# A change to a kernel

A Trainium2 kernel in Tile. Each change is traced through the code before it is run; then its result is given, and at the end why.

## The inputs

The reference program's inputs, by name, type and shape:

~~~text
x: float32 [3125, 256]
src: int32 [50000]
dst: int32 [50000]
edge_attr_2: float32 [50000, 2]
L0_gnn_W_forward: float32 [64, 256]
L0_gnn_W_reverse: float32 [64, 256]
L0_gnn_attn_forward: float32 [1, 4, 64]
L0_mix_Wq: float32 [4, 256, 256]
L0_mix_Wk: float32 [4, 256, 256]
L0_mix_Wv: float32 [4, 256, 256]
L0_mix_Wo: float32 [4, 256, 256]
L0_mix_bo: float32 [4, 256]
L0_mix_ln1_g: float32 [4, 256]
L0_mix_ln1_b: float32 [4, 256]
L0_mix_W1: float32 [4, 256, 1024]
L0_mix_b1: float32 [4, 1024]
L0_mix_W2: float32 [4, 1024, 256]
L0_mix_b2: float32 [4, 256]
L0_mix_ln2_g: float32 [4, 256]
L0_mix_ln2_b: float32 [4, 256]
L0_ffn_gate_w: float32 [256, 8]
L0_ffn_gate_b: float32 [8]
L0_ffn_W1: float32 [8, 256, 512]
L0_ffn_b1: float32 [8, 512]
L0_ffn_W2: float32 [8, 512, 256]
L0_ffn_b2: float32 [8, 256]
L1_gnn_weight: float32 [512, 256]
L1_gnn_bias: float32 [256]
L1_mix_w_qkv: float32 [256, 768]
L1_mix_b_qkv: float32 [768]
L1_mix_kln_g: float32 [32]
L1_mix_kln_b: float32 [32]
L1_mix_vln_g: float32 [32]
L1_mix_vln_b: float32 [32]
L1_mix_w1: float32 [256, 256]
L1_mix_b1: float32 [256]
L1_mix_w2: float32 [256, 256]
L1_mix_b2: float32 [256]
L1_ffn_Wr: float32 [256, 8]
L1_ffn_br: float32 [8]
L1_ffn_W1: float32 [8, 256, 256]
L1_ffn_b1: float32 [8, 256]
L1_ffn_g1: float32 [8, 256]
L1_ffn_be1: float32 [8, 256]
L1_ffn_m1: float32 [8, 256]
L1_ffn_v1: float32 [8, 256]
L1_ffn_W2: float32 [8, 256, 256]
L1_ffn_b2: float32 [8, 256]
L1_ffn_g2: float32 [8, 256]
L1_ffn_be2: float32 [8, 256]
L1_ffn_m2: float32 [8, 256]
L1_ffn_v2: float32 [8, 256]
L1_ffn_Wo: float32 [8, 256, 256]
L1_ffn_bo: float32 [8, 256]
~~~

## The kernel

This version passes the check below. Parts that the changes do not touch are left out, as marked.

~~~python
from contextlib import ExitStack, contextmanager
import concourse.bass as bass
import concourse.tile as tile
from concourse import mybir
from concourse.masks import make_identity
from concourse._compat import with_exitstack
F32 = mybir.dt.float32
I32 = mybir.dt.int32
AF = mybir.ActivationFunctionType
ALU = mybir.AluOpType
AX = mybir.AxisListType
N, E, D = 3125, 50000, 256
P = 125
NT = N // P
ET = E // P
KC = D // 128
# ... lines 17 to 21 left out
NH = 8
DH = D // NH
# ... lines 24 to 46 left out
def bc(ap, axis, n):
    a = ap.unsqueeze(axis)
    shape = list(a.shape)
    shape[axis] = n
    return a.to_broadcast(shape)
Q = 128
LAST = N - (NT - 1) * Q
NPAD = NT * Q
QB = 108
NS = 4 * QB
CH = 16
NCH = NS // CH
C4 = 260
RB, RE = 400, E // 400
SEG = E // 4 + 1
ME = 256
# ... lines 63 to 75 left out
def _windows():
# ... lines 77 to 85 left out
        return next((t for t in range(N) if mean[t] - dev[t] >= k), N - 1)
    wins, a = [], 0
    for b in range(1, QB + 1):
        wide = False
        if b < QB:
            x, y = node(a * Q), min(float(N), node((b + 1) * Q))
            edges = E * ((y / N) ** 0.5 - (x / N) ** 0.5)
# ... lines 93 to 116 left out
    X = pre.tile([Q, NT, D], F32, name="X", tag="X")
# ... lines 118 to 137 left out
def fast_path(ctx: ExitStack, tc: tile.TileContext, i, out, ident, flag, X):
    nc = tc.nc
    const = ctx.enter_context(tc.tile_pool(name="fconst", bufs=1))
    psum = ctx.enter_context(tc.tile_pool(name="fpsum", bufs=1, space=bass.MemoryType.PSUM))
    dram = ctx.enter_context(tc.tile_pool(name="fdram", bufs=1, space=bass.MemoryType.DRAM))
    stat = ctx.enter_context(tc.tile_pool(name="fstat", bufs=3))
    def ps(kind, shape):
        return psum.tile(shape, F32, name=kind, tag=kind, bufs=2)
    iota = const.tile([Q, Q], F32, name="iota", tag="iota")
    nc.gpsimd.iota(iota, pattern=[[1, Q]], base=0, channel_multiplier=0, allow_small_or_imprecise_dtypes=True)
    ones = const.tile([Q, Q], F32, name="ones", tag="ones")
# ... lines 149 to 152 left out
    nc.gpsimd.affine_select(out=earlier, in_=earlier, compare_op=ALU.is_gt, fill=0.0, base=0,
                            pattern=[[1, Q]], channel_multiplier=-1)
# ... lines 155 to 158 left out
    nc.gpsimd.affine_select(out=below, in_=below, compare_op=ALU.is_gt, fill=0.0, base=0,
                            pattern=[[1, NE], [-1, NE]], channel_multiplier=0)
# ... lines 161 to 170 left out
    def col(name, k):
        a = _COLS[name][0] + k
        return cols[:, a:a + 1]
# ... lines 174 to 182 left out
    def rows(t):
        return LAST if t == NT - 1 else Q
# ... lines 185 to 199 left out
        pt = ps("tr", [Q, KC, Q])
# ... lines 201 to 210 left out
    def one_hot(pool, b, n, tag="oh", bufs=2):
        oh = pool.tile([Q, 4, Q], F32, name="oh", tag=tag, bufs=bufs)
# ... lines 213 to 225 left out
    def softmax_of(pool, lg):
        n = lg.shape[1]
        m = pool.tile([Q, n], F32, name="sm_m", tag="sm_m", bufs=2)
        nc.vector.tensor_reduce(m, lg, AX.X, ALU.max)
# ... lines 230 to 232 left out
        nc.vector.tensor_reduce(s, lg, AX.X, ALU.add)
# ... lines 234 to 237 left out
        pt = ps("tr", [NE, n, Q])
# ... lines 239 to 244 left out
            py = ps("acc", [Q, D])
            nc.tensor.matmul(py, cT[:, j, :], bt, start=True, stop=True)
            nc.vector.tensor_tensor(X[:, t0 + j, :], py, X[:, t0 + j, :], ALU.add)
    def add_expert(py, cw, t):
        r = rows(t)
        nc.vector.scalar_tensor_tensor(X[0:r, t, :], py, cw, X[0:r, t, :], op0=ALU.mult, op1=ALU.add)
    slot = const.tile([Q, 2, NT], I32, name="slot", tag="slot")
    gate = const.tile([Q, 2, NT], F32, name="gate", tag="gate")
    used = const.tile([Q, NE], F32, name="used", tag="used")
    nc.gpsimd.iota(used, pattern=[[ST, NE]], base=0, channel_multiplier=0, allow_small_or_imprecise_dtypes=True)
    first = const.tile([Q, NE], F32, name="first", tag="first")
    nc.gpsimd.iota(first, pattern=[[ST, NE]], base=0, channel_multiplier=0, allow_small_or_imprecise_dtypes=True)
# ... lines 257 to 259 left out
    Mall = const.tile([Q, NCH, 4], F32, name="Mall", tag="Mall")
# ... lines 261 to 263 left out
    with ExitStack() as l0:
        wp = l0.enter_context(tc.tile_pool(name="w0", bufs=1))
        g0 = l0.enter_context(tc.tile_pool(name="g0", bufs=1))
        rowQ = g0.tile([Q, QB], I32, name="rowQ", tag="rowQ")
        cnt = g0.tile([Q, QB], F32, name="cnt", tag="cnt")
        mv1, rs1, mv2, rs2 = (g0.tile([Q, NT] + ([2] if k % 2 == 0 else []), F32, name=f"ln{k}", tag=f"ln{k}")
                              for k in range(4))
        nc.vector.memset(mv1, 0.0)
        table = dram.tile([NPAD, 136], F32, name="table", tag="table")
        SEGM = 12 * SEG
        etab = dram.tile([4 * SEGM], F32, name="etab", tag="etab")
        marks = dram.tile([QB * Q + NPAD, 4], F32, name="marks", tag="marks")
        zero = g0.tile([Q, D], F32, name="zero", tag="zero")
# ... lines 277 to 289 stand in the diff
            for c in range(c0, c1):
                held[c] = (e3, srcI, nil, c0 * CH)
        def sort_edges(c0, c1):
            a, z = c0 * CH // 4, c1 * CH // 4
            n, h = z - a, slice(4 * a, 4 * z)
# ... lines 295 to 301 stand in the diff
            nc.vector.scalar_tensor_tensor(own, e3[:, :, 0], -float(NPAD), own, op0=ALU.add, op1=ALU.mult)
            nc.vector.tensor_scalar(src1[:, h], own, float(NPAD), None, op0=ALU.add)
        def quads_of_edges():
            def tmp(name, shape, dt=F32, tag="", p=Q):
                many = {"gt": 3, "acc0": 4, "oh": 2, "vs": 2}.get(tag, 1)
                return g0.tile([p] + shape, dt, name=name, tag=tag, bufs=many)
# ... lines 308 to 329 stand in the diff
            ef = et.rearrange("p j f -> p (j f)")
# ... lines 331 to 345 stand in the diff
            nc.vector.tensor_tensor(up, dF[:, 1:W + 1], dF[:, 0:W], ALU.is_ge)
# ... lines 347 to 352 stand in the diff
                nc.gpsimd.memset(lim[:, 1, q:q + 1], float(z - 1 if z < RB else z))
            low = tmp("low", [NT - 1, SW], tag="oh")
            nc.gpsimd.memset(low, 0.0)
            low0 = tmp("low0", [SEEK[0][1]], tag="acc0")
            nb = tmp("nb", [NT], tag="h3")
            for q, (a, z) in enumerate(SEEK):
                nc.vector.tensor_scalar(low[:, q - 1, 0:z - a] if q else low0, bB[:, a:z], nid[:, q:q + 1], None,
                                        op0=ALU.is_lt)
            nc.vector.tensor_reduce(nb[:, 1:NT], low, AX.X, ALU.add)
            nc.vector.tensor_reduce(nb[:, 0:1], low0, AX.X, ALU.add)
# ... lines 363 to 368 left out
            nc.vector.tensor_reduce(oks[:, 0:1], good, AX.X, ALU.min)
            nc.vector.tensor_scalar(nb, nb, -1.0, 0.0, op0=ALU.add, op1=ALU.max)
            nbI = tmp("nbI", [NT], I32, tag="h5")
            nc.vector.tensor_copy(nbI, nb)
            drow = i["dst"].rearrange("(b j) -> b j", j=RE)
            got = []
            for k, (a, z) in enumerate(((0, 13), (13, 19), (19, NT))):
# ... lines 376 to 389 stand in the diff
            nc.gpsimd.tensor_copy(shift[:, 0:Q - 1], ident[:, 1:Q])
            last = tmp("last", [Q], tag="acc0", p=1)
            nc.gpsimd.memset(last, 0.0)
            nc.gpsimd.memset(last[:, Q - 1:Q], 1.0)
            pn = ps("seg", [Q, NT])
            nc.tensor.matmul(pn, shift, EC[:, 0:NT], start=True, stop=False)
            nc.tensor.matmul(pn, last, EC[0:1, 1:NT + 1], start=False, stop=True)
            mk = tmp("mk", [NT, 4], tag="h7")
            nc.vector.tensor_copy(mk[:, :, 0], nid)
            nc.vector.tensor_copy(mk[:, :, 1], EC[:, 0:NT])
            nc.vector.tensor_copy(mk[:, :, 3], pn)
            deg = tmp("deg", [NT], tag="h2")
            nc.vector.tensor_tensor(deg, mk[:, :, 3], EC[:, 0:NT], ALU.subtract)
# ... lines 403 to 405 left out
            nqI = tmp("nqI", [NT], I32, tag="h5")
            nc.vector.tensor_copy(nqI, deg)
            nc.vector.tensor_scalar(nqI, nqI, 2, None, op0=ALU.logical_shift_right)
            nq = tmp("nq", [NT], tag="h8")
            nc.vector.tensor_copy(nq, nqI)
            pq = ps("seg", [Q, 2, NT])
            nc.tensor.matmul(pq[:, 0, :], earlier, nq, start=True, stop=True)
# ... lines 413 to 421 stand in the diff
            nc.vector.tensor_scalar(nid, nid, float(QB * Q), None, op0=ALU.add)
            nc.vector.tensor_scalar(has, nq, 0.5, None, op0=ALU.is_gt)
            to = tmp("to", [NT], tag="h2")
            nc.vector.tensor_tensor(to, mk[:, :, 2], nid, ALU.subtract)
            nc.vector.tensor_tensor(to, to, has, ALU.mult)
            nc.vector.tensor_tensor(to, to, nid, ALU.add)
            nc.vector.tensor_scalar(to, to, float(QB * Q + NPAD - 1), 0.0, op0=ALU.min, op1=ALU.max)
            toI = tmp("toI", [NT], I32, tag="h5")
            nc.vector.tensor_copy(toI, to)
            for q in range(NT):
                put = nc.gpsimd.indirect_dma_start(
                    out=marks[:, :], out_offset=bass.IndirectOffsetOnAxis(ap=toI[:, q:q + 1], axis=0),
                    in_=mk[:, q, :], in_offset=None)
                tc.add_to_no_dep_group("marks", put.ins)
                tc.declare_no_dep(put.ins, group="marks", reason="no two nodes have the same first quad")
            yield
            mb = tmp("mb", [Q, 4], tag="m0", p=QB)
            nc.sync.dma_start(mb, marks[0:QB * Q, :].rearrange("(b j) c -> b j c", b=QB))
            sc = tmp("sc", [4, Q], tag="m1", p=QB)
            for f in range(4):
                nc.vector.tensor_tensor_scan(sc[:, f, :], mb[:, :, f], mb[:, :, f], 0.0, ALU.max, ALU.max)
            pt = ps("seg", [4, QB])
            nc.tensor.transpose(pt, sc[:, :, Q - 1], ident[0:QB, 0:QB])
            ce = tmp("ce", [QB + 1], tag="acc0", p=4)
            cs = tmp("cs", [QB + 1], tag="acc0", p=4)
            nc.vector.memset(ce[:, 0:1], 0.0)
            nc.vector.tensor_copy(ce[:, 1:QB + 1], pt)
            nc.vector.tensor_tensor_scan(cs, ce, ce, 0.0, ALU.max, ALU.max)
            pt = ps("seg", [QB, 4])
            nc.tensor.transpose(pt, cs[:, 0:QB], ident[0:4, 0:4])
            cr = tmp("cr", [4], tag="h2", p=QB)
# ... lines 453 to 455 left out
            k4 = tmp("k4", [Q], tag="acc0", p=QB)
            nc.gpsimd.iota(k4, pattern=[[1, Q]], base=0, channel_multiplier=Q, allow_small_or_imprecise_dtypes=True)
            fe = tmp("fe", [3, Q], tag="m0", p=QB)
# ... lines 459 to 463 left out
            pt = ps("seg", [Q, 3, QB])
            for f in range(3):
                nc.tensor.transpose(pt[:, f, :], fe[:, f, :], ident[0:QB, 0:QB])
            nc.vector.tensor_copy(cnt, pt[:, 1, :])
            eI = tmp("eI", [2, QB], I32, tag="acc0")
# ... lines 469 to 480 left out
            pe = ps("seg", [Q, 2, QB])
# ... lines 482 to 502 left out
            nc.vector.tensor_reduce(oks[:, 4:5], wide, AX.X, ALU.min)
            rc = tmp("rc", [NC], tag="h5")
            nc.gpsimd.iota(rc, pattern=[[Q, NC]], base=0, channel_multiplier=1, allow_small_or_imprecise_dtypes=True)
# ... lines 506 to 510 left out
            nc.vector.tensor_reduce(ok, oks, AX.X, ALU.min)
            pt = ps("seg", [1, Q])
            nc.tensor.transpose(pt, ok, ident)
            ok1 = tmp("ok1", [1], tag="h7", p=1)
            nc.vector.tensor_reduce(ok1, pt, AX.X, ALU.min)
# ... lines 516 to 518 left out
        with ExitStack() as s:
            tmp = s.enter_context(tc.tile_pool(name="t0", bufs=1))
            quads = quads_of_edges()
            next(quads)
            wcat = tmp.tile([Q, KC, 2, 68], F32, name="wcat", tag="wcat")
            at = tmp.tile([64, 4], F32, name="at", tag="at")
            nc.sync.dma_start(at, i["attnT"])
            pa = ps("seg", [Q, KC, 2, 4])
# ... lines 527 to 533 left out
            for t0, n in TG:
# ... lines 535 to 539 left out
                for j in range(n):
                    x = X[:, t0 + j, :]
                    normed(x, x, mv, rs, j)
                    pt = transposed(x)
                    xt = tmp.tile([Q, KC, Q], F32, name="xt", tag="xt", bufs=3)
                    nc.scalar.copy(xt, pt)
                    pm = ps("mm", [Q, 136])
                    product(pm, [xt[:, k, :] for k in range(KC)],
# ... lines 548 to 554 stand in the diff
            nc.sync.dma_start(tok[e * ST:(e + 1) * ST, :].rearrange("(p r) c -> p r c", p=Q), bc(zero, 1, ST // Q))
            if e == NE - 1:
# ... lines 557 to 565 stand in the diff
            q0, q1 = b0 // 4, b1 // 4
            e3, _, nil, first = held[c]
            m = m2[c % 2]
            for h0 in range(b0, b1, 8):
                gt = gts.pop(h0)
# ... lines 571 to 577 left out
            nc.vector.tensor_tensor(sc, sc, bc(nil[:, b0 - first:b1 - first], 2, 4), ALU.add)
            cm = g0.tile([Q, 4], F32, name="cm", tag="cm", bufs=2)
            nc.vector.tensor_reduce(cm, sc.rearrange("p j h -> p h j"), AX.X, ALU.max)
            yield
            pt = ps("seg", [4, Q])
            nc.tensor.transpose(pt, cm, ident)
            m4 = g0.tile([4, 1], F32, name="m4", tag="m4", bufs=2)
            nc.vector.tensor_reduce(m4, pt, AX.X, ALU.max)
            dg = g0.tile([4, 4], F32, name="dg", tag="dg", bufs=2)
            nc.vector.tensor_scalar(dg, ident[:4, :4], m4, None, op0=ALU.mult)
            yield
            pb = ps("seg", [Q, 4])
            nc.tensor.matmul(pb, ones4, dg, start=True, stop=True)
            R = None
            if c:
                nc.vector.tensor_tensor(Mall[:, c, :], pb, Mall[:, c - 1, :], ALU.max)
                R = g0.tile([Q, 4], F32, name="R", tag="R", bufs=2)
                nc.vector.tensor_tensor(R, Mall[:, c - 1, :], Mall[:, c, :], ALU.subtract)
                nc.scalar.activation(R, R, AF.Exp)
            else:
                nc.vector.tensor_copy(Mall[:, c, :], pb)
            w = g0.tile([Q, CH, 4], F32, name="w", tag="w", bufs=2)
# ... lines 600 to 602 left out
            oh = one_hot(g0, q0, q1 - q0)
            for h0 in range(b0, b1, 8):
                v = g0.tile([Q, 8, C4], F32, name="vals", tag="vals0")
# ... lines 606 to 611 left out
                vs = g0.tile([Q, 2, C4], F32, name="vs", tag="vs", bufs=2)
                nc.vector.tensor_tensor(vs, v4[:, :, 0, :], v4[:, :, 1, :], ALU.add)
# ... lines 614 to 618 left out
                        open_seg[w_] = ps("seg", [Q, C4])
# ... lines 620 to 648 left out
        def fetch(c):
            for h0 in range(c * CH, (c + 1) * CH, 8):
                gt = g0.tile([Q, 8, 136], F32, name="gt", tag="gt", bufs=3)
                _, srcI, _, first = held[c]
                for b in range(h0, h0 + 8):
                    gather(gt[:, b - h0, :], table, srcI, b - first)
                gts[h0] = gt
        big = l0.enter_context(tc.tile_pool(name="big", bufs=1))
        work = l0.enter_context(tc.tile_pool(name="work", bufs=2))
        hT = big.tile([Q, KC, NT, Q], F32, name="hT", tag="hT")
        scale = float(DH) ** -0.25
# ... lines 660 to 671 left out
        def mixer():
            deviations(mv1, rs1, 0, NT)
            begun = None
            for l in range(L):
# ... lines 676 to 708 left out
                def queries(u):
# ... lines 710 to 712 left out
                    pq = ps("mm", [Q, n, D])
# ... lines 714 to 736 left out
                cx = [ps("acc", [Q, D + 1]) for _ in range(2)]
# ... lines 738 to 757 left out
                for a in range(2):
                    cn.append(work.tile([Q, D], F32, name="cn", tag="h", bufs=3))
# ... lines 760 to 764 left out
                for k in range(KC):
                    cT.append(work.tile([Q, 2, Q], F32, name="cT", tag="qT"))
# ... lines 767 to 770 left out
                pc = ps("acc", [Q, 2, Q])
# ... lines 772 to 779 left out
                    pm = ps("acc", [Q, D])
# ... lines 781 to 785 left out
                for u, (t0, n) in enumerate(units):
                    q = qs.pop(u)
                    qT = []
                    for j in range(n):
                        pt = transposed(q[:, j, :])
                        qT.append(work.tile([Q, KC, Q], F32, name="qT", tag="qT"))
# ... lines 792 to 795 left out
                        py = ps("acc", [Q, D])
# ... lines 797 to 809 left out
                for c, (t0, n) in enumerate(chunks):
                    nxt = chunks[c + 1][1] if c + 1 < len(chunks) else 0
                    gT = big.tile([Q, NF, n * Q], F32, name="gT", tag="kv", bufs=2)
                    if l == L - 1:
                        late.insert(0, fold(t0, n))
                    w = width(t0, n)
                    for f in range(NF):
                        pm = ps("mm", [Q, w])
                        product(pm, [w1[:, k, f * 128:(f + 1) * 128] for k in range(KC)],
                                [hT[:, k, t0:t0 + n, :].rearrange("p j c -> p (j c)")[:, 0:w] for k in range(KC)])
                        nc.scalar.activation(gT[:, f, 0:w], pm, AF.Gelu, bias=col("b1", l * NF + f))
                        if f % 2 and f // 2 < nxt:
                            ff.rows(c + 1, f // 2)
                        yield 0.45 * n / NT / NF
                    if c == len(chunks) - 1 and l < L - 1:
                        begun = Keys(l + 1)
                        begun.rows(0)
                    for j in range(n):
                        t = t0 + j
                        r = rows(t)
                        py = ps("acc", [r, D])
# ... lines 831 to 837 left out
                    if l == L - 1:
                        late.append(dispatch(t0, n))
                if l < L - 1:
                    deviations(mv1, rs1, EARLY + 6, 3)
        class Keys:
            def __init__(self, l):
                self.l = l
                self.hn = big.tile([Q, NT, D + 1], F32, name="hn", tag="kv", bufs=2)
                nc.vector.memset(self.hn[:, :, D:D + 1], 1.0)
            def rows(self, t):
                h = self.hn[:, t, 0:D]
                normed(h, X[:, t, :], mv1, rs1, t)
                pt = transposed(h)
                for k in range(KC):
                    nc.scalar.activation(hT[:, k, t, :], pt[:, k, :], AF.Identity,
                                         bias=col("ln1_b", self.l * KC + k), scale=col("ln1_g", self.l * KC + k))
        class Forward:
            def __init__(self, l, chunks, w1, w2, b2):
                self.l, self.chunks, self.b2 = l, chunks, b2
            def rows(self, c, j):
                t, l = self.chunks[c][0] + j, self.l
                h = work.tile([Q, D], F32, name="h2", tag="h", bufs=3)
# ... lines 860 to 879 stand in the diff
        nc.sync.dma_start(wt, i["gate_w"].rearrange("(k p) e -> p k e", p=Q))
        gb = row_load(g0, "gate_b")
        FA = g0.tile([Q, NCH, 4], F32, name="FA", tag="FA")
        def end_of_edges():
            for _ in todo:
                pass
            nc.vector.tensor_tensor(FA, Mall, bc(Mall[:, NCH - 1, :], 1, NCH), ALU.subtract)
            nc.scalar.activation(FA, FA, AF.Exp)
        def fold(t0, n):
            xs = X[:, t0:t0 + n, :]
            x0 = g0.tile([Q, 4, D], F32, name="x0", tag="gt", bufs=3)
# ... lines 891 to 893 left out
            ac = g0.tile([Q, 4, C4], F32, name="ac", tag="gt", bufs=3)
# ... lines 895 to 899 left out
            F = g0.tile([Q, 4, 4], F32, name="F", tag="F", bufs=2)
            for j in range(n):
                nc.vector.tensor_copy(F[:, j, :], FA[:, closed[t0 + j], :])
            den = g0.tile([Q, 4, 4], F32, name="den", tag="den", bufs=2)[:, 0:n]
# ... lines 904 to 911 left out
        def dispatch(t0, n):
# ... lines 913 to 915 left out
            hd = g0.tile([Q, 4, D], F32, name="hd", tag=f"m{t0 // 4 % 2}")
            pg = ps("seg", [Q, n, NE])
# ... lines 918 to 926 left out
            def small(name):
                return g0.tile([Q, 4, NE], F32, name=name, tag=name, bufs=2)[:, 0:n, :]
            lg = small("lg")
            nc.vector.tensor_tensor(lg, pg, bc(gb, 1, n), ALU.add)
            ov = g0.tile([Q, 2, 4, NE, NE], F32, name="over", tag="gt", bufs=3)
# ... lines 932 to 938 left out
            nc.vector.tensor_reduce(took, over, AX.X, ALU.add)
            nc.vector.tensor_scalar(took, took, 1.5, None, op0=ALU.is_lt)
            yield
            if t0 + n == NT:
                nc.gpsimd.affine_select(out=took[:, n - 1, :], in_=took[:, n - 1, :], compare_op=ALU.is_gt, fill=0.0,
                                        base=LAST, pattern=[[0, NE]], channel_multiplier=-1)
            pp = ps("seg", [Q, 2, n, NE])
            nc.tensor.matmul(pp[:, 0], earlier, took, start=True, stop=True)
            nc.tensor.matmul(pp[:, 1], ones, took, start=True, stop=True)
# ... lines 948 to 956 left out
            nc.vector.tensor_reduce(sf[:, 0, :], sel, AX.X, ALU.min)
            nc.vector.tensor_scalar(sf[:, 0, :], sf[:, 0, :], BIG, None, op0=ALU.add)
            nc.vector.tensor_tensor(sel, took, at, ALU.mult)
            nc.vector.tensor_reduce(sf[:, 1, :], sel, AX.X, ALU.max)
            nc.vector.tensor_copy(slot[:, :, t0:t0 + n], sf)
            for j in range(n):
                r = rows(t0 + j)
# ... lines 964 to 970 left out
            softmax_of(g0, lg)
            cw = small("cw")
            nc.vector.tensor_tensor(cw, took, lg, ALU.mult)
            for k in range(2):
                nc.vector.tensor_tensor(sel, at, bc(sf[:, k, :], 2, NE), ALU.is_equal)
# ... lines 976 to 986 stand in the diff
                clear(cleared)
                cleared += 1
            if late:
                for _ in range(2 if len(late) > 1 else 1):
                    with queued():
                        if late and next(late[0], 0) == 0:
                            late.pop(0)
            while due is not None and done >= due:
                with queued():
                    due = next(todo, (0, None))[1]
        for rest in late:
# ... lines 998 to 1001 left out
    lp = ctx.enter_context(tc.tile_pool(name="lp", bufs=1))
    xT = lp.tile([Q, KC, NT, Q], F32, name="xnT", tag="xnT")
    def weights(name, n, k=KC):
        t = lp.tile([Q, k, n], F32, name=f"w_{name}", tag=f"w_{name}")
        nc.sync.dma_start(t, i[name].rearrange("(k p) c -> p k c", p=Q))
        return t
    def layer1_weights():
        w = {}
        w["qkv"] = weights("m_wqkv", 3 * D)
        w["kvb"] = row_load(lp, "kv_b")
        lng = row_load(lp, "kvln_g").rearrange("p (s d) -> p s d", s=2)
        lnb = row_load(lp, "kvln_b").rearrange("p (s d) -> p s d", s=2)
# ... lines 1014 to 1016 left out
        w["gb"] = row_load(lp, "g_bias")
        mb2 = row_load(lp, "m_b2")
        w["br"] = row_load(lp, "br")
# ... lines 1020 to 1022 left out
        w["fbo"] = lp.tile([NE, D], F32, name="fbo", tag="fbo")
        nc.sync.dma_start(w["fbo"], i["f_bo"])
        hm = lp.tile([Q, KC + 1, 2 * NH], F32, name="hm", tag="hm")
        for k in range(KC + 1):
            v = (w["qkv"][:, k, D:3 * D] if k < KC else w["kvb"]).rearrange("p (h d) -> p h d", d=DH)
            nc.vector.tensor_reduce(hm[:, k, :], v, AX.X, ALU.add)
            nc.vector.tensor_scalar(hm[:, k, :], hm[:, k, :], 1.0 / DH, None, op0=ALU.mult)
            nc.vector.tensor_tensor(v, v, bc(hm[:, k, :], 2, DH), ALU.subtract)
        yield w
        nc.vector.tensor_tensor(w["gb"], w["gb"], mb2, ALU.add)
        w["qT"] = lp.tile([Q, KC, D], F32, name="wqT", tag="wqT")
# ... lines 1034 to 1055 left out
    with ExitStack() as l0e:
        ew = l0e.enter_context(tc.tile_pool(name="ew", bufs=2))
# ... lines 1058 to 1063 left out
        be = cols_of("e_b1").rearrange("p (e f) -> p f e", f=HB)
        def table_of_tiles():
            def tmp(name, shape, dt=F32):
                return ew.tile([Q] + shape, dt, name=name, tag=name, bufs=1)
            tiles, ti = tmp("tiles", [NE]), tmp("ti", [NE], I32)
# ... lines 1069 to 1137 left out
        def turned(hr):
# ... lines 1139 to 1142 left out
            hT = ew.tile([Q, KC, ME], F32, name="hTe", tag="hTe")
# ... lines 1144 to 1146 left out
        def tiles_of_experts(k0, k1):
            nonlocal l1w
            loaded = {k: load(k) for k in range(k0, min(k0 + 3, k1))}
            hT = turned(loaded[k0][2])
            for k in range(k0, k1):
                w1, w2, _, b2 = loaded.pop(k)
                gT = ew.tile([Q, HB, ME], F32, name="egT", tag="egT")
                for f in range(HB):
                    pm = ps("mm", [Q, ME])
                    product(pm, [w1[:, c, f * 128:(f + 1) * 128] for c in range(KC)], [hT[:, c, :] for c in range(KC)])
                    nc.scalar.activation(gT[:, f, :], pm, AF.Gelu,
                                         bias=be[:, f, k:k + 1] if k < NE else b1[:, k - NE, f:f + 1])
                if k + 1 < k1:
                    hT = turned(loaded[k + 1][2])
                py = ps("acc", [Q, 2, D])
# ... lines 1162 to 1171 left out
                next(table, None)
                if k >= 9 and k % 3 == 0:
                    l1w = next(ready, l1w)
# ... lines 1175 to 1183 left out
    wk = ctx.enter_context(tc.tile_pool(name="wk", bufs=2))
# ... lines 1185 to 1189 left out
    def norms_of_experts():
        for s in ("1", "2"):
            g = lp.tile([Q, NE * KC], F32, name=f"bn_s{s}", tag=f"bn_s{s}")
            nc.scalar.activation(g, cols_of("f_v" + s), AF.Sqrt, bias=eps3)
            nc.vector.reciprocal(g, g)
            nc.vector.tensor_tensor(g, g, cols_of("f_g" + s), ALU.mult)
            b = lp.tile([Q, NE * KC], F32, name=f"bn_b{s}", tag=f"bn_b{s}")
            nc.vector.tensor_tensor(b, cols_of("f_b" + s), cols_of("f_m" + s), ALU.subtract)
            nc.vector.tensor_tensor(b, b, g, ALU.mult)
            nc.vector.tensor_tensor(b, b, cols_of("f_be" + s), ALU.add)
            bn.append((g, b))
    ENT = [(0, 2), (2, 3)] + [(t, 4) for t in range(5, NT, 4)]
# ... lines 1202 to 1209 stand in the diff
        if g < len(ENT):
            t0, n = ENT[g]
            yes[g] = wk.tile([Q, 8, D], F32, name="ye", tag="gt1", bufs=3)
            for j in range(n):
                r = rows(t0 + j)
# ... lines 1215 to 1218 left out
    def add_y(t):
        g = ENT_OF[t]
        t0, n = ENT[g]
        r = rows(t)
# ... lines 1223 to 1228 left out
        if t == t0 + n - 1:
            a, b, c = (rsx[:, k, t0:t0 + n] for k in range(3))
            nc.scalar.activation(a, mvx[:, t0:t0 + n, 1], AF.Sqrt, bias=eps5)
# ... lines 1232 to 1235 left out
    def norm_y(t):
        xn = wk.tile([Q, D], F32, name="xn", tag="h", bufs=2)
        nc.scalar.activation(xn, X[:, t, :], AF.Identity, scale=rsx[:, 0, t:t + 1], bias=rsx[:, 1, t:t + 1])
        pt = transposed(xn)
        nc.scalar.copy(xT[:, :, t, :], pt)
        nc.scalar.activation(X[:, t, :], X[:, t, :], AF.Identity, scale=rsx[:, 2, t:t + 1], bias=rsx[:, 1, t:t + 1])
    def product_y(t):
# ... lines 1243 to 1245 left out
        py = ps("seg", [Q, D])
        product(py, [xT[:, k, t, :] for k in range(KC)], [l1w["g"][:, KC + k, :] for k in range(KC)])
        nc.scalar.copy(yts[t0][:, t - t0, :], py)
        if t == t0 + n - 1:
            nc.sync.dma_start(xtab[t0 * Q:(t0 + n) * Q, :].rearrange("(t p) c -> p t c", p=Q), yts.pop(t0)[:, 0:n, :])
    def keys_values():
# ... lines 1252 to 1264 stand in the diff
                ks_ = c4("kv").rearrange("p s (h d) -> p s h d", d=DH)
                kv, sq = ks_[:, 0], ks_[:, 1]
                nc.vector.tensor_tensor(kv.rearrange("p h d -> p (h d)"), pm, l1w["kvb"], ALU.add)
                nc.scalar.activation(sq, kv, AF.Square)
                va = wk.tile([Q, 2 * NH], F32, name="va", tag="va")
# ... lines 1270 to 1280 stand in the diff
        sv = lp.tile([Q, 2], F32, name="sumv", tag="sumv")
        cf = l1w["cf"]
        for a in range(2):
            nc.vector.tensor_copy(sv[:, a:a + 1], cx[a][:, Q:Q + 1])
            nc.vector.tensor_tensor(cb[:, a, :], cx[a][:, 0:Q], cf[:, 0, :], ALU.mult)
# ... lines 1286 to 1290 left out
        contexts.append(cb)
# ... lines 1292 to 1299 left out
    kvsteps, due = keys_values(), 0
    for t in range(NT):
# ... lines 1302 to 1306 left out
        while due < 0.75 * t - 0.5:
            next(kvsteps)
            due += 1
    norms_of_experts()
    def mixer1():
# ... lines 1312 to 1319 left out
        wf = lp.tile([Q, KC, D], F32, name="wf", tag="wf")
        bf = lp.tile([Q, KC], F32, name="bf", tag="bf")
        for a in range(KC):
# ... lines 1323 to 1325 left out
            pb = ps("mm", [Q, 1])
            product(pb, [G[:, k, a * Q:(a + 1) * Q] for k in range(KC)], [col("q_b", k) for k in range(KC)])
# ... lines 1328 to 1343 left out
                py = ps("acc", [r, D])
# ... lines 1345 to 1372 left out
    def experts():
        ahead = iter(())
        for m, ts in enumerate(BACK):
            t0, n = ts[-1], len(ts)
            w = width(t0, n)
            if m == 0:
                while not complete.issuperset(ts):
                    yield None
                ahead = route(ts)
# ... lines 1382 to 1388 left out
            ahead, begun = iter(()), False
            for e in range(NE):
                if e >= 3 and nxt and not begun and complete.issuperset(nxt):
                    ahead, begun = route(nxt), True
                h = [xc[:, k, 0:w] for k in range(KC)]
                for s in range(2):
                    hn = c4(f"fh{s}")
                    for a in range(KC):
# ... lines 1397 to 1399 left out
                        nc.scalar.activation(hn[:, a, 0:w], pm, AF.Relu, bias=bn[s][1][:, c:c + 1],
                                             scale=bn[s][0][:, c:c + 1])
# ... lines 1402 to 1408 left out
                    py = ps("acc", [r, D])
# ... lines 1410 to 1414 left out
        py = ps("acc", [Q, D])
        product(py, [xT[:, k, q, :] for k in range(KC)], [l1w["g"][:, k, :] for k in range(KC)])
        o = wk.tile([Q, D], F32, name="o", tag="h", bufs=2)
        nc.scalar.activation(o, ac, AF.Copy, scale=rdeg[:, q:q + 1])
# ... lines 1419 to 1429 left out
    fetched, hot, segs, sums = {}, {}, {}, {}
# ... lines 1431 to 1445 left out
    def sum_group(g):
        with queued():
            oh, gt = hot.pop(g), fetched.pop(g)
# ... lines 1449 to 1453 left out
                    segs[w] = ps("seg", [Q, D])
# ... lines 1455 to 1460 left out
    def to_buckets1(w, sg):
        for q, mask in reversed(shares(w)):
            if q not in sums:
                sums[q] = wk.tile([Q, D], F32, name="sum", tag="sum", bufs=4)
# ... lines 1465 to 1490 left out
def general_path(ctx: ExitStack, tc: tile.TileContext, i, out, x0):
    nc = tc.nc
    const = ctx.enter_context(tc.tile_pool(name="const", bufs=1))
    psum = ctx.enter_context(tc.tile_pool(name="psum", bufs=1, space=bass.MemoryType.PSUM))
    dram = ctx.enter_context(tc.tile_pool(name="dram", bufs=1, space=bass.MemoryType.DRAM))
    def ps(kind, shape):
        bufs = {"tr": 2, "mm": 2, "acc": 2, "eq": 1, "seg": 1}[kind]
        return psum.tile(shape, F32, name=kind, tag=kind, bufs=bufs)
# ... lines 1499 to 1501 left out
    before = const.tile([P, P], F32, name="before", tag="before")
    nc.gpsimd.memset(before, 1.0)
    nc.gpsimd.affine_select(out=before, in_=before, compare_op=ALU.is_gt, fill=0.0, base=0,
                            pattern=[[-1, P]], channel_multiplier=1)
    below = const.tile([P, NE, NE], F32, name="below", tag="below")
    nc.gpsimd.memset(below, 1.0)
    nc.gpsimd.affine_select(out=below, in_=below, compare_op=ALU.is_gt, fill=0.0, base=0,
                            pattern=[[1, NE], [-1, NE]], channel_multiplier=0)
    spare = const.tile([P, 1], F32, name="spare", tag="spare")
    nc.gpsimd.iota(spare, pattern=[[0, 1]], base=N, channel_multiplier=1,
                   allow_small_or_imprecise_dtypes=True)
# ... lines 1513 to 1518 left out
    zero = const.tile([P, C0], F32, name="zero", tag="zero")
# ... lines 1520 to 1522 left out
    def col(name, k):
        a = _COLS[name][0] + k
        return cols[:, a:a + 1]
# ... lines 1526 to 1560 left out
        pt = ps("tr", [128, KC, P])
# ... lines 1562 to 1585 left out
        pg = ps("seg", [P, c])
# ... lines 1587 to 1598 left out
    with ExitStack() as l0:
        X = x0[0:P]
# ... lines 1601 to 1615 left out
        at = wp.tile([64, 4], F32, name="at", tag="at")
        nc.sync.dma_start(at, i["attnT"])
        pa = ps("seg", [128, KC, 2, 4])
# ... lines 1619 to 1651 left out
        pt = ps("seg", [4, P])
# ... lines 1653 to 1657 left out
        pm = ps("seg", [P, 4])
# ... lines 1659 to 1684 left out
        big = l0.enter_context(tc.tile_pool(name="big", bufs=1))
        work = l0.enter_context(tc.tile_pool(name="work", bufs=2))
        hT = big.tile([128, KC, NT, P], F32, name="hT", tag="hT")
        scale = float(DH) ** -0.25
        for l in range(L):
# ... lines 1690 to 1705 left out
            for t in range(NT):
# ... lines 1707 to 1709 left out
                for k in range(KC):
                    nc.scalar.activation(hT[:, k, t, :], pt[:, k, :], AF.Identity,
                                         bias=col("ln1_b", l * KC + k), scale=col("ln1_g", l * KC + k))
# ... lines 1713 to 1727 left out
            cx = [ps("acc", [128, 129]) for _ in range(2)]
# ... lines 1729 to 1752 left out
            for t0 in range(0, NT, 2):
                n = min(2, NT - t0)
                pq = ps("mm", [P, n, D])
# ... lines 1756 to 1774 left out
                    py = ps("acc", [P, D])
# ... lines 1776 to 1786 left out
                        nc.vector.tensor_scalar(hc[:, k, j, :], pt[:, k, :], col("ln2_g", l * KC + k),
                                                col("ln2_b", l * KC + k), op0=ALU.mult, op1=ALU.add)
# ... lines 1789 to 1796 left out
                    py = ps("acc", [P, D])
# ... lines 1798 to 1802 left out
    X = x0[0:P]
# ... lines 1804 to 1840 left out
        pg = ps("seg", [P, NT, NE])
# ... lines 1842 to 1851 left out
            pt = ps("seg", [NE, n, P])
# ... lines 1853 to 1857 left out
                py = ps("acc", [P, D])
# ... lines 1859 to 1863 left out
    with ExitStack() as l0e:
        ep = l0e.enter_context(tc.tile_pool(name="ep", bufs=1))
        ew = l0e.enter_context(tc.tile_pool(name="ew", bufs=2))
# ... lines 1867 to 1870 left out
        of = over.rearrange("p t e f -> p t (e f)")
# ... lines 1872 to 1893 left out
                    py = ps("acc", [P, D])
                    product(py, [gT[:, f, j * P:(j + 1) * P] for f in range(NB)], [w2[:, f, :] for f in range(NB)])
                    add_expert(X, py, cw, t0 + j, e)
    with ExitStack() as l1:
        lp = l1.enter_context(tc.tile_pool(name="lp", bufs=1))
        work = l1.enter_context(tc.tile_pool(name="work1", bufs=2))
# ... lines 1900 to 1932 left out
        cx = [ps("acc", [128, 128]) for _ in range(2)]
        for t in range(NT):
            pm = ps("mm", [P, 2 * D])
            product(pm, [xT[:, k, t, :] for k in range(KC)], [wqkv[:, k, D:3 * D] for k in range(KC)])
            kv = work.tile([P, 2 * NH, DH], F32, name="kv", tag="kv")
# ... lines 1938 to 1981 left out
                py = ps("acc", [P, D])
# ... lines 1983 to 2002 left out
                py = ps("acc", [P, D])
# ... lines 2004 to 2015 left out
    with ExitStack() as l1e:
        ep = l1e.enter_context(tc.tile_pool(name="ep1", bufs=1))
        ew = l1e.enter_context(tc.tile_pool(name="ew1", bufs=2))
# ... lines 2019 to 2032 left out
        for e in range(NE):
# ... lines 2034 to 2038 left out
            for t0, n in CHUNKS:
                h = [xT[:, k, t0:t0 + n, :].rearrange("p j c -> p (j c)") for k in range(KC)]
                for s in range(2):
                    hn = ew.tile([128, KC, n * P], F32, name=f"fh{s}", tag=f"fh{s}")
                    for a in range(KC):
# ... lines 2044 to 2046 left out
                        nc.scalar.activation(hn[:, a, :], pm, AF.Relu, bias=bn[s][1][:, c:c + 1],
                                             scale=bn[s][0][:, c:c + 1])
# ... lines 2049 to 2051 left out
                    py = ps("acc", [P, D])
# ... lines 2053 to 2057 left out
def kernel(**inputs):
# ... lines 2059 to 2076 left out
    rows = {
# ... lines 2078 to 2108 left out
~~~

## The check

Each version is built for the chip and then run in the instruction-level simulator with its race detector on. The run must end, and the outputs must be finite and agree with the reference within bounds. A version can fail by a data race, a semaphore race, a deadlock, NaN or inf, wrong values, a read of memory that it has not written, or a refusal by the build. The simulator fills memory that was never written with NaN and refuses most reads of bytes that still belong to an earlier tile. Tile gives a tile its slot at its first write; tiles of one tag take their slots in the order in which the code first writes them, while other ready work may be reordered; a deadlock over slots is found when the kernel is built. The race detector takes semaphore waits and drains, with what follows from them, as order. Queue order serves between TensorE's matmuls and transposes, except in the row-tile case below; on another engine it does not order a compute instruction's write after an earlier compute instruction's read, whatever the distance. It also counts as data races, when nothing orders them, two engines on one PSUM bank and 32-partition quadrant, reads included; two matmuls from different row tiles of one tiling mode into one bank and quadrant; and two Pool instructions in which different Q7 cores both read or both write the same 16 partitions, the cores being counted from each operand's start partition. A wait on an engine's compute instruction covers its earlier compute instructions. Most reads of SBUF or PSUM bytes last written under another tensor's name are refused, padding included.

## Change 1, to the kernel above

~~~diff
--- before.py
+++ after.py
@@ -277,13 +277,14 @@
         nc.vector.memset(zero, 0.0)
         oks = const.tile([Q, 8], F32, name="oks", tag="oks")
         nc.vector.memset(oks, 1.0)
-        READ = [(0, 3)] + [(c, c + 4) for c in range(3, NCH, 4)]
+        READ = [(0, 3), (3, 9), (9, 18), (18, NCH)]
+        FIRST = 0.085
         held = {}
         def read_edges(c0, c1):
             rows12 = etab.rearrange("(r c) -> r c", c=12)
-            es = g0.tile([Q, CH, 12], F32, name="es", tag="es", bufs=2)
-            srcI = g0.tile([Q, 4 * CH], I32, name="srcI", tag="srcI", bufs=2)
-            nil = g0.tile([Q, 4 * CH], F32, name="nil", tag="nil", bufs=2)
+            es = g0.tile([Q, 9 * CH // 4, 12], F32, name="es", tag="es", bufs=2)
+            srcI = g0.tile([Q, 9 * CH], I32, name="srcI", tag="srcI", bufs=2)
+            nil = g0.tile([Q, 9 * CH], F32, name="nil", tag="nil", bufs=2)
             for b in range(c0 * CH // 4, c1 * CH // 4):
                 gather(es[:, b - c0 * CH // 4, :], rows12, rowQ, b)
             e3 = es.rearrange("p b (j f) -> p (b j) f", f=3)
@@ -295,7 +296,7 @@
             e3, srcI, nil, _ = held[c0]
             e3 = e3[:, 0:4 * n, :]
             nc.vector.tensor_copy(srcI[:, 0:4 * n], e3[:, :, 0])
-            own = g0.tile([Q, CH, 4], F32, name="own", tag="own")[:, 0:n, :]
+            own = g0.tile([Q, 9 * CH // 4, 4], F32, name="own", tag="own")[:, 0:n, :]
             nc.vector.tensor_tensor(own, bc(cnt[:, a:z], 2, 4), bc(iota[:, 0:4], 1, n), ALU.is_gt)
             own = own.rearrange("p b j -> p (b j)")
             nc.vector.tensor_scalar(nil[:, 0:4 * n], own, -1.0, 1e30, op0=ALU.add, op1=ALU.mult)
@@ -308,22 +309,16 @@
             P1 = Q - 3
             W = E // P1
             bI = tmp("bI", [RB], I32, tag="m0", p=1)
-            nc.sync.dma_start(bI, i["dst"].rearrange("(o b j) -> o b j", o=1, j=RE)[:, :, 0])
+            nc.scalar.dma_start(bI, i["dst"].rearrange("(o b j) -> o b j", o=1, j=RE)[:, :, 0])
             dI = tmp("dI", [W + 1], I32, tag="gt", p=P1)
             nc.gpsimd.memset(dI[:, W:W + 1], NPAD)
             d2 = i["dst"].rearrange("(p j) -> p j", p=P1)
-            nc.sync.dma_start(dI[:, 0:W], d2)
-            nc.sync.dma_start(dI[0:P1 - 1, W:W + 1], d2[1:P1, 0:1])
+            nc.scalar.dma_start(dI[:, 0:W], d2)
+            nc.scalar.dma_start(dI[0:P1 - 1, W:W + 1], d2[1:P1, 0:1])
             sI = tmp("sI", [W], I32, tag="gt", p=P1)
             nc.scalar.dma_start(sI, i["src"].rearrange("(p j) -> p j", p=P1))
             at2 = tmp("at2", [W, 2], tag="gt", p=P1)
             nc.scalar.dma_start(at2, i["edge_attr_2"].rearrange("(p j) w -> p j w", p=P1))
-            bF = tmp("bF", [RB], tag="vs", p=1)
-            nc.vector.tensor_copy(bF, bI)
-            pb = ps("seg", [Q, RB])
-            nc.tensor.matmul(pb, ones[0:1, :], bF, start=True, stop=True)
-            bB = tmp("bB", [RB], tag="m0")
-            nc.vector.tensor_copy(bB, pb)
             et = tmp("et", [W, 3], tag="m1", p=P1)
             nc.gpsimd.tensor_copy(et[:, :, 0], sI)
             nc.gpsimd.tensor_copy(et[:, :, 1:3], at2)
@@ -331,15 +326,21 @@
             for k in range(4):
                 a = k * SEGM
                 if k:
-                    nc.scalar.dma_start(etab[a:a + 3 * W - 3 * k].rearrange("(p j) -> p j", p=1), ef[0:1, 3 * k:3 * W])
+                    nc.gpsimd.dma_start(etab[a:a + 3 * W - 3 * k].rearrange("(p j) -> p j", p=1), ef[0:1, 3 * k:3 * W])
                     a += 3 * W - 3 * k
                 q = 1 if k else 0
-                nc.scalar.dma_start(etab[a:a + 3 * W * (P1 - q)].rearrange("(p j) -> p j", j=3 * W), ef[q:P1, :])
+                nc.gpsimd.dma_start(etab[a:a + 3 * W * (P1 - q)].rearrange("(p j) -> p j", j=3 * W), ef[q:P1, :])
                 a += 3 * W * (P1 - q)
-                nc.scalar.dma_start(etab[a:(k + 1) * SEGM].rearrange("(p j) -> p j", p=1), zero[0:1, 0:(k + 1) * SEGM - a])
-            nc.scalar.dma_start(marks[0:QB * Q, :].rearrange("(p a r) c -> p a (r c)", p=QB, a=2),
+                nc.gpsimd.dma_start(etab[a:(k + 1) * SEGM].rearrange("(p j) -> p j", p=1), zero[0:1, 0:(k + 1) * SEGM - a])
+            nc.gpsimd.dma_start(marks[0:QB * Q, :].rearrange("(p a r) c -> p a (r c)", p=QB, a=2),
                                 bc(zero[0:QB, :], 1, 2))
             yield
+            bF = tmp("bF", [RB], tag="vs", p=1)
+            nc.vector.tensor_copy(bF, bI)
+            pb = ps("seg", [Q, RB])
+            nc.tensor.matmul(pb, ones[0:1, :], bF, start=True, stop=True)
+            bB = tmp("bB", [RB], tag="m0")
+            nc.vector.tensor_copy(bB, pb)
             dF = tmp("dF", [W + 1], tag="gt", p=P1)
             nc.vector.tensor_copy(dF, dI)
             up = tmp("up", [W], tag="gt", p=P1)
@@ -347,6 +348,8 @@
             nc.vector.tensor_reduce(oks[0:P1, 1:2], up, AX.X, ALU.min)
             nid = tmp("nid", [NT], tag="h1")
             nc.gpsimd.iota(nid, pattern=[[Q, NT]], base=0, channel_multiplier=1, allow_small_or_imprecise_dtypes=True)
+            nidI = tmp("nidI", [NT], I32, tag="h11")
+            nc.gpsimd.iota(nidI, pattern=[[Q, NT]], base=0, channel_multiplier=1)
             lim = tmp("lim", [2, NT], tag="h2")
             for q, (a, z) in enumerate(SEEK):
                 nc.gpsimd.memset(lim[:, 0, q:q + 1], float(a))
@@ -376,14 +379,14 @@
                 g = tmp("got", [z - a, RE], I32, tag="gt" if k else "vals0")
                 for q in range(a, z):
                     gather(g[:, q - a, :], drow, nbI, q)
-                    got.append(g[:, q - a, :])
+                got.append((a, g))
             yield
             EC = tmp("EC", [NT + 1], tag="h6")
             nc.gpsimd.memset(EC[:, NT:NT + 1], float(E))
-            for q in range(NT):
-                gf = tmp("gf", [RE], tag="oh")
-                nc.vector.tensor_scalar(gf, got[q], nid[:, q:q + 1], None, op0=ALU.is_lt)
-                nc.vector.tensor_reduce(EC[:, q:q + 1], gf, AX.X, ALU.add)
+            for a, g in got:
+                z = a + g.shape[1]
+                nc.vector.tensor_tensor(g, g, bc(nidI[:, a:z], 2, RE), ALU.is_lt)
+                nc.vector.tensor_reduce(EC[:, a:z], g, AX.X, ALU.add)
             nc.vector.scalar_tensor_tensor(EC[:, 0:NT], nb, float(RE), EC[:, 0:NT], op0=ALU.mult, op1=ALU.add)
             shift = tmp("shift", [Q], tag="acc0")
             nc.gpsimd.memset(shift, 0.0)
@@ -413,9 +416,7 @@
             nc.tensor.matmul(pq[:, 1, :], ones, nq, start=True, stop=True)
             tot = tmp("tot", [NT + 1], tag="h9")
             nc.vector.memset(tot[:, 0:1], 0.0)
-            nc.vector.tensor_copy(tot[:, 1:NT + 1], pq[:, 1, :])
-            for q in range(1, NT):
-                nc.vector.tensor_tensor(tot[:, q + 1:q + 2], tot[:, q:q + 1], tot[:, q + 1:q + 2], ALU.add)
+            nc.vector.tensor_tensor_scan(tot[:, 1:NT + 1], ones[:, 0:NT], pq[:, 1, :], 0.0, ALU.mult, ALU.add)
             nc.vector.tensor_tensor(mk[:, :, 2], pq[:, 0, :], tot[:, 0:NT], ALU.add)
             nc.vector.tensor_scalar(oks[:, 2:3], tot[:, NT:NT + 1], float(QB * Q), None, op0=ALU.is_le)
             has = tmp("has", [NT], tag="h10")
@@ -548,7 +549,6 @@
                             [wcat[:, k].rearrange("p a b -> p (a b)") for k in range(KC)])
                     nc.scalar.copy(tb[:, j, :], pm)
                 nc.sync.dma_start(table[t0 * Q:(t0 + n) * Q, :].rearrange("(t p) c -> p t c", p=Q), tb[:, 0:n, :])
-                next(quads, None)
         def clear(e):
             with queued():
                 nc.vector.memset(zero, 0.0)
@@ -557,9 +557,7 @@
                 nc.sync.dma_start(xtab[NPAD:NPAD + 1, :], zero[0:1, :])
                 a = (MT - 4) * ME
                 nc.sync.dma_start(yex[a:MT * ME, :].rearrange("(p r) c -> p r c", p=Q), bc(zero, 1, 4 * ME // Q))
-        m2 = [g0.tile([Q, CH, 69], F32, name=f"m{k}", tag=f"m{k}") for k in range(2)]
-        for k in range(2):
-            nc.gpsimd.memset(m2[k][:, :, 68:69], 1.0)
+        m2 = []
         def chunk(c):
             b0, b1 = c * CH, (c + 1) * CH
             n, k = CH, 8
@@ -860,20 +858,32 @@
                 normed(h, X[:, t, :], mv2, rs2, t)
                 pt = transposed(h)
                 for k in range(KC):
-                    nc.vector.tensor_scalar(hT[:, k, t, :], pt[:, k, :], col("ln2_g", l * KC + k),
-                                            col("ln2_b", l * KC + k), op0=ALU.mult, op1=ALU.add)
+                    nc.scalar.activation(hT[:, k, t, :], pt[:, k, :], AF.Identity,
+                                         bias=col("ln2_b", l * KC + k), scale=col("ln2_g", l * KC + k))
                 nc.vector.tensor_tensor(X[:, t, :], X[:, t, :], self.b2, ALU.add)
         def edges():
+            for due in (0.007, 0.0225, 0.0245, 0.0255):
+                next(quads)
+                yield None, due
+            read_edges(*READ[0])
+            yield None, 0.05
+            sort_edges(*READ[0])
+            for k in range(2):
+                m2.append(g0.tile([Q, CH, 69], F32, name=f"m{k}", tag=f"m{k}"))
+                nc.gpsimd.memset(m2[k][:, :, 68:69], 1.0)
+                fetch(k)
+            read_edges(*READ[1])
+            yield None, FIRST
             steps = 5 + 3 * CH // 8
             for c in range(NCH):
                 for j, _ in enumerate(chunk(c)):
-                    yield c, 0.08 + 0.75 * (c + (j + 1) / steps) / NCH
+                    yield c, FIRST + (0.83 - FIRST) * (c + (j + 1) / steps) / NCH
                 for part in READ:
                     if c + 2 == part[0]:
                         sort_edges(*part)
                 if c + 2 < NCH:
                     fetch(c + 2)
-                for part in READ:
+                for part in READ[2:]:
                     if c + 3 == part[0]:
                         read_edges(*part)
         wt = g0.tile([Q, KC, NE], F32, name="wt", tag="wt")
@@ -976,11 +986,7 @@
                 nc.vector.tensor_tensor(sel, sel, cw, ALU.mult)
                 nc.vector.tensor_reduce(gate[:, k, t0:t0 + n], sel, AX.X, ALU.add)
             yield
-        read_edges(*READ[0])
-        sort_edges(*READ[0])
-        for ahead in range(2):
-            fetch(ahead)
-        done, due, todo, late, cleared = 0.0, 0.08, edges(), [], 0
+        done, due, todo, late, cleared = 0.0, 0.0, edges(), [], 0
         for step in mixer():
             done += step / L
             if cleared < NE and done >= 0.1 + 0.07 * cleared:
@@ -1202,8 +1208,8 @@
     ENT_OF = {t0 + j: g for g, (t0, n) in enumerate(ENT) for j in range(n)}
     mvx = lp.tile([Q, NT, 2], F32, name="mvx", tag="mvx")
     rsx = lp.tile([Q, 3, NT], F32, name="rsx", tag="rsx")
-    kvs = [lp.tile([Q, 4, Q + 1], F32, name=f"kvs{k}", tag=f"kvs{k}") for k in range(3)]
-    for k in range(3):
+    kvs = [lp.tile([Q, 4, Q + 1], F32, name=f"kvs{k}", tag=f"kvs{k}") for k in range(4)]
+    for k in range(4):
         nc.vector.memset(kvs[k][:, :, Q:Q + 1], 1.0)
     yes, yts = {}, {}
     def fetch_y(g):
@@ -1252,13 +1258,13 @@
         cx = [ps("acc", [Q, Q + 1]) for _ in range(2)]
         ks = ps("seg", [Q, 2, Q + 1])
         def sums(t):
-            kv, r = kvs[t % 3], rows(t)
+            kv, r = kvs[t % 4], rows(t)
             se = dict(start=(t == 0), stop=(t == NT - 1))
             for a in range(2):
                 nc.tensor.matmul(cx[a], kv[0:r, 2 + a, 0:Q], kv[0:r, a, :], **se)
             nc.tensor.matmul(ks.rearrange("p a c -> p (a c)"), ones[0:r, :], kv[0:r, 0:2, :].rearrange("p a c -> p (a c)"),
                              **se)
-        for t in range(NT + 2):
+        for t in range(NT + 3):
             if t < NT:
                 pm = ps("mm", [Q, 2 * D])
                 product(pm, [xT[:, k, t, :] for k in range(KC)], [l1w["qkv"][:, k, D:3 * D] for k in range(KC)])
@@ -1270,11 +1276,11 @@
                 nc.vector.tensor_reduce(va, sq, AX.X, ALU.add)
                 nc.scalar.activation(va, va, AF.Sqrt, bias=eps5, scale=1.0 / DH)
                 nc.vector.reciprocal(va, va)
-                nc.vector.tensor_tensor(kvs[t % 3][:, :, 0:Q].rearrange("p g (h d) -> p g h d", d=DH),
+                nc.vector.tensor_tensor(kvs[t % 4][:, :, 0:Q].rearrange("p g (h d) -> p g h d", d=DH),
                                         kv.rearrange("p (g h) d -> p g h d", g=4),
                                         bc(va, 2, DH).rearrange("p (g h) d -> p g h d", g=4), ALU.mult)
-            if t >= 2:
-                sums(t - 2)
+            if t >= 3:
+                sums(t - 3)
             yield
         cb = lp.tile([Q, 2, Q], F32, name="cb1", tag="four")
         c2 = lp.tile([Q, Q], F32, name="cb2", tag="cb2")
~~~

### Trace

1. The hunks in order.
   - READ, `FIRST`: edge parts become (0,3), (3,9), (9,18), (18,27); `es`, `srcI`, `nil` and `own` grow in g0.
   - Quads, first part: the `dI` and `bI` loads go to the scalar queue, and the `etab` and `marks` writes to the gpsimd queue. `bF`, `pb` and `bB` move past the first yield.
   - `nidI`: new int32 tile, tag `h11`.
   - `got`: holds whole tiles; one in-place int32 compare and one reduce per tile.
   - `tot`: one scan replaces a copy and a serial loop.
   - `next(quads, None)` leaves the TG loop.
   - `m2`: filled later, tags `m0` and `m1`.
   - Forward.rows: the scaling of `hT` moves to ScalarE.
   - `edges()`: runs quads, the first reads, sorts and fetches; `due` starts at 0.0.
   - `kvs`: three tiles become four, and the lag of `sums` goes from 2 to 3.

2. Sizes of the parts. NS = 4*108 = 432, CH = 16, so NCH = 27. The largest part has 9 chunks, which is 9*16/4 = 36 rows of `es`; the tile has `9 * CH // 4` = 36. In `sort_edges(9, 18)`, a = 36, z = 72, n = 36, so 4n = 144 = 9*CH, the width of `srcI` and `nil`. Chunk 17 has `first` = 144, b0 = 272 and b1 = 288, hence `nil[:, 128:144]`. Chunk 26 has first = 288, b0 = 416, again 128:144. The bounds hold.

3. Do two buffers of `es`, `srcI` and `nil` serve the order? Part 0 is read and sorted, chunks 0 and 1 fetched, part 1 read. After chunk 0 comes `fetch(2)`, still part 0. After chunk 1, `c + 2 == 3` sorts part 1 before `fetch(3)`. Part 2 is read after chunk 6 (`c + 3 == 9`) and sorted after chunk 7, before `fetch(9)`. Its slot is part 0's, last used by chunk 2. Part 3 is read after chunk 15 and sorted after 16; part 1 ended at chunk 8. `READ[2:]` skips only parts already read. There is no third live holder, so no slot cycle.

4. The `gt` tag. `fetch(0)` and `fetch(1)` make four tiles on three slots. The fourth waits for the first half of chunk 0, whose data is in the first tile, so the wait can be met. Before them come `dI`, `sI`, `at2`: `dF` needs a slot while `dI` is live, but the copies to `et` precede it in code and free `sI` and `at2`. `up` takes the other one. The two later `g` tiles of tag `gt` take slots after `up` is reduced, and each lives until its reduce, before any fetch. This closes.

5. The moved `bB` block. `bI` and `bB` share `m0` with one slot. `bF` is copied from `bI` first, then `pb` is filled from `bF`, then `bB` is written; the release of `bI` hangs on the copy only. `et` on `m1` does not cross it. `pb` is 400 fp32, 1600 bytes, within a bank. `bB` is written before the `low` loop reads it.

6. The queue moves. `etab` and `marks` are DRAM tiles, so Tile orders the scatter and the gathers after these writes by semaphore; the Trainium skill's page on DMA says only the completion semaphore orders dependent DMAs, and nothing here leans on queue order. Neither a cast nor a transpose is involved, so both queues are legal. Lengths for k = 1: a = 150012, +1197 = 151209, +1200*124 = 300009, leaving 15 zeros to 300024; unchanged. `zero` is rewritten by `clear` from done 0.1 on, a tracked write after these reads.

7. The in-place compare. `g` is [128, z-a, 125] int32; `bc(nidI[:, a:z], 2, RE)` is [128, z-a, 125]. Both are SBUF and start at partition 0. Every element of `g` is gathered: q from a to z-1. The Trainium skill's VectorE page says integers convert to fp32, exact below 2^24; node numbers stay under 3200. The output is 0 or 1 in int32, and the reduce writes fp32 into `EC[:, a:z]`, sums at most 125. The accumulation output is full fp32, so low precision does not arise. Slices 0:13, 13:19, 19:25 cover 25 columns. `nidI` is written by its own iota with the same pattern as `nid`.

8. The scan. With state 0.0, each step gives 1*state + pq[q]: tot[1] = pq0, tot[2] = pq0 + pq1, tot[25] = the total. The old loop gave the same. `ones[:, 0:NT]` is SBUF and `pq[:, 1, :]` is the only PSUM tensor input, which the Trainium skill's PSUM page permits. `tot[:, 0:1]` is still set to zero.

9. The generator count. One `next(quads)` remains in the t0 block and four more come in `edges()`, none with a default, so five yields are needed or StopIteration becomes an error. Three yields are printed: after the zeroing of `marks`, after `got`, after the scatter. Lines 469 to 480, 482 to 502 and 516 to 518 are left out and may hold the others. This stays open. Equally, the fourth resume must reach the writes of `rowQ`, `cnt` and `oks`; `cnt` and some writes of `oks` are printed before line 469, the write of `rowQ` is not visible.

10. Driving `edges()`. `due` = 0.0, so the first mixer step resumes it; the sequence 0.007, 0.0225, 0.0245, 0.0255, 0.05, 0.085 rises, and chunk yields run from 0.085 to 0.83. The consumer takes `[1]`, so the None in front is harmless there. `end_of_edges` drains `todo`. Quads now interleave with the mixer: its PSUM kind is `seg`, while the printed mixer lines hold `acc`, `mm` and `tr`. No shared slot is held across a resume.

11. `m2` appended before `chunk(0)` is first driven. Tags `m0` and `m1` were held by `fe` and `sc`, among others, all earlier in code. Column 68 is set by memset for both tiles, columns before it are the chunk's business as earlier. `hd` takes the tags after the edges. Closed.

12. Forward.rows. The activation reads `pt` in PSUM with [128,1] `scale` and `bias`, computing the same affine; the Trainium skill's ScalarE page gives func(scale*in + bias). It is the form that `Keys.rows` prints.

13. `kvs`. For t = 3, tile 3 is written and `sums(0)` reads tile 0; t = 4 rewrites tile 0 after that read, tracked. At t = 27, `sums(24)` closes the group with stop. The four ones columns are set by `range(4)`. Yields of the loop in `keys_values` are 28 instead of 27; the printed loop takes 18 by t = 24 (0.75*24 - 0.5 = 17.5), and the drain of the rest is left out.

14. Space. g0 grows by 2*(960 + 320 + 320) + 320 bytes plus one small tile, about 3.6 KB; lp by 2080 bytes. The totals cannot be formed from the printed lines.

15. Weighing. No printed line yields a race, a slot cycle, an unwritten read or a wrong index. The remaining doubts are the number of yields in left-out lines and the space total, either of which would stop the build. The riskiest new access is the in-place compare on `g` with `nidI`, closed by the full gather for q from a to z-1 and by exact fp32 for small integers. The forecast is a pass.

Verdict before the run: it passes the check (chance of passing: 73 in 100).

### Result

The version passed the check.

## Why change 1 passed

A near version deadlocked:

~~~text
DeadlockException: Deadlock detected!
Tile bB_609 (needed by I-610, InstTensorCopy from kernel.py::343) is waiting for a slot of tag 'm0' of pool 'g0' (bufs=1); all of that tag's slots are held by m0_546.
Tile acc_9975 (needed by I-9976, InstMatmult from kernel.py::206) is waiting for a slot of tag 'acc' (without tag= or offset=, a tile's tag is its name) of pool 'fpsum' (bufs=2); all of that tag's slots are held by acc_9955, acc_9965.
Tile h2_10267 (needed by I-10268, InstTensorScalarPtr from kernel.py::198) is waiting for a slot of tag 'h' of pool 'work' (bufs=3); all of that tag's slots are held by h2_10066, h2_10096, h2_10222.
[cut]
~~~

From that version to this one:

~~~diff
--- before.py
+++ after.py
@@ -558,7 +558,5 @@
                 a = (MT - 4) * ME
                 nc.sync.dma_start(yex[a:MT * ME, :].rearrange("(p r) c -> p r c", p=Q), bc(zero, 1, 4 * ME // Q))
-        m2 = [g0.tile([Q, CH, 69], F32, name=f"m{k}", tag=f"m{k}") for k in range(2)]
-        for k in range(2):
-            nc.gpsimd.memset(m2[k][:, :, 68:69], 1.0)
+        m2 = []
         def chunk(c):
             b0, b1 = c * CH, (c + 1) * CH
@@ -871,6 +869,8 @@
             yield None, 0.05
             sort_edges(*READ[0])
-            for ahead in range(2):
-                fetch(ahead)
+            for k in range(2):
+                m2.append(g0.tile([Q, CH, 69], F32, name=f"m{k}", tag=f"m{k}"))
+                nc.gpsimd.memset(m2[k][:, :, 68:69], 1.0)
+                fetch(k)
             read_edges(*READ[1])
             yield None, FIRST
~~~

The fragile place is tag `m0` of `g0`, which has one slot. `bI`, `bB`, `mb`, `fe`, `m2[0]` and later `hd` are among the tiles that share it. Tile gives a slot at the first write, and same-tag tiles are first written in code order.

In the near version `m2[0]` was created and its column 68 memset before `edges()` was ever driven. All but the first stretch of the quads generator now runs inside `edges()`. So `bB`, written there by `nc.vector.tensor_copy(bB, pb)`, came after `m2[0]` in code. The message shows this: `bB_609` waits for `m0` and the slot is held by `m0_546`, the tile named `f"m{k}"`. `m2[0]` is released only after all its users, the chunks. These need `nil`, which `sort_edges` makes from `cnt`, and the quads build `cnt` by way of `bB`, so the wait is circular. The `acc` and `h` waits are likely work stuck behind it; the text is cut.

The passing version starts with `m2 = []` and appends each tile, with its memset, after the four `next(quads)` calls and `sort_edges(*READ[0])`. Every printed quads tile on `m0` and `m1` then precedes `m2` in code and can be released first. In the kernel before the change, the quads were advanced in the `TG` loop by `next(quads, None)`, ahead of the `m2` memsets. The slot rule comes from the check's statement and the message.

On a chip. No chip run of this version is shown, and a pass in the simulator leaves that open.

The trace in hindsight. The forecast was right. Step 11 decided it: `m2` comes after the quads' tiles on `m0` and `m1`. Step 15 nevertheless named the in-place compare as the riskiest access. Step 4 is false where it says the two later `g` tiles "take slots after `up` is reduced": by the printed tags the first can take `dI`'s slot, free once `dF` is copied, and the second `dF`'s, free once `up` is computed. Most of the other numbers recount correctly. Step 9's open doubt rested on left-out lines; the pass settles that the generator has the yields that five `next` calls need, though only three are printed. Step 14's space total is likewise settled as fitting the build.

To carry over. When a generator's work is moved later into another loop, list every tile on its single-slot tags, and check that no long-lived tile of the same tag is first written before the moved tiles whose results that tile's users need.
